# A change to a kernel

A Trainium2 kernel in raw Bass. Each change is traced through the code before it is run; then its result is given, and at the end why.

## The inputs

From the reference program:

~~~python
kernel_name = 'mk_dlrm_tower_d1_rec_r8_2d8ee4'
~~~

The reference program's inputs, by name, type and shape:

~~~text
dense_ctx: float32 [2048, 16]
ids: int32 [2048, 16]
tbl_0: float32 [12500, 16]
tbl_1: float32 [1250, 16]
tbl_2: float32 [1250, 16]
tbl_3: float32 [125000, 16]
tbl_4: float32 [1000, 16]
tbl_5: float32 [1250, 16]
tbl_6: float32 [12500, 16]
tbl_7: float32 [1000, 16]
tbl_8: float32 [12500, 16]
tbl_9: float32 [125000, 16]
tbl_10: float32 [1000, 16]
tbl_11: float32 [12500, 16]
tbl_12: float32 [1250, 16]
tbl_13: float32 [1000, 16]
tbl_14: float32 [125000, 16]
tbl_15: float32 [1000, 16]
r_x0: float32 [2048, 39, 16]
W_top1: float32 [272, 512]
b_top1: float32 [512]
W_top2: float32 [512, 256]
b_top2: float32 [256]
W_top3: float32 [256, 1]
L0_rec_w: float32 [16, 16, 16]
L0_rec_alpha: float32 [624, 16]
L0_rec_hv: float32 [16, 16, 1]
~~~

## The kernel

This version passes the check below.

~~~python
from contextlib import ExitStack
import concourse.bass as bass
from concourse import mybir
B, F, S, D, K = 2048, 39, 16, 16, 16
P = 128
HB = 256
NH = B // HB
CH = 2 * HB
NCH = B // CH
UNITS = 2 * ((F + 7) // 8)
BT = CH // P
NT = B // P
FT = (F + 7) // 8
HP = D // 2
QH = HP // 2
CW = 8
ZW = 2 * K
H1, H2 = 512, 256
VOCAB = [12500, 1250, 1250, 125000, 1000, 1250, 12500, 1000, 12500, 125000, 1000, 12500, 1250, 1000, 125000, 1000]
TP = 125
HOT = [12, 1, 2, 5, 4, 7, 10, 13, 15]
LATE, LATE_FROM = HOT[0], 2
N_FIRST = 4
KT = {f: VOCAB[f] // TP for f in HOT}
KT_AT = {f: sum(KT[g] for g in HOT[:n]) for n, f in enumerate(HOT)}
KT_ALL = sum(KT.values())
PACKS = [HOT[1:1 + N_FIRST], HOT[1 + N_FIRST:], [LATE]]
PACK_K = [sum(KT[f] for f in pack) for pack in PACKS]
SIZES = [(0, 4, 10), (4, 9, 8)]
assert all(KT[f] == size for lo, hi, size in SIZES for f in HOT[lo:hi])
SIZE_OF = {f: n for n, (lo, hi, _) in enumerate(SIZES) for f in HOT[lo:hi]}
SUMS = [[1, 2, 4, 5, LATE], [7, 10, 13, 15]]
SUM_RUNS = [[(0, 2, 2, 3), (4, 1, 1, 1)], [(0, 3, 1, 3), (3, 1, 1, 1)]]
SUM_W = 5 * D
def first_hot(n):
    return 0 if n >= LATE_FROM else 1
UH = FT
FILL_OF = [0, 0, 1, 1, 2]
FILL_UNITS = [[0, 1], [2, 3], [4]]
X_TILES = 3
UNIT_TILE = [0, 0, 1, 1, 2]
LAST_UNIT = [1, 3, 4]
TILE_LOADS = [1, 1, 2]
TILE_ROWS = [32, 32, 16]
X_ROWS = sum(TILE_ROWS)
NX = 5
NPROD = 3
NPLANE = 9
Y_TILES, QT = 4, 32
GATHERED = [[[f for f in fs if f not in HOT[first_hot(n):]] for fs in ([0, 1, 2, 3, 4, 5, 6], [7, 8, 9, 10, 11, 12, 13], [14, 15])] for n in range(NH)]
FILL_PACK = [max([p for p, pack in enumerate(PACKS[:2]) for f in pack if f < top]) for top in (7, 14, 16)]
def _windows():
    found = []
    for ft in range(FT):
        fs = range(8 * ft, min(8 * ft + 8, F))
        found.append(next((base, inner) for base in range(S * D) for inner in range(4, 9)
                          if all(0 <= 256 * f // F - (base + 13 * (f % 8 // 2) + inner * (f % 2))
                                 and (256 * f + 255) // F - (base + 13 * (f % 8 // 2) + inner * (f % 2)) < CW
                                 for f in fs)))
    return found
WINDOWS = _windows()
def window_start(f):
    base, inner = WINDOWS[f // 8]
    return base + 13 * (f % 8 // 2) + inner * (f % 2)
EC = max(window_start(f) for f in range(8 * FT)) + CW
AT_IDENT, AT_H_MASK, AT_K_MASK, AT_ROW = 0, P, 3 * P, 3 * P + K
N_CONSTS = AT_ROW + len(SIZES)
STEPS = UH * NH
BEFORE = -1
PLANES = {}
for _at, (_lo, _hi) in enumerate([(1, 1 + N_FIRST), (1 + N_FIRST, len(HOT))]):
    for _k in range(max(KT[f] for f in HOT[_lo:_hi])):
        PLANES.setdefault(BEFORE, []).append((0, _lo, min(_hi, sum(KT[f] > _k for f in HOT)), _k))
KEEPS = {}
FIRST_PICKS = 6
for _n in range(1, NH):
    _steps = range(1, 2) if _n == 1 else range(4, 7) if _n == 2 else range(7, 11) if _n == 3 else range(UH * (_n - 1) - 4, UH * (_n - 1) + 1)
    _most = max(KT.values())
    for _k in range(_most):
        PLANES.setdefault(_steps[_k * len(_steps) // _most], []).append((_n, first_hot(_n), sum(KT[f] > _k for f in HOT), _k))
    KEEPS[_steps[-1] + 2] = _n
ALL_PLANES = [plane for s in sorted(PLANES) for plane in PLANES[s]]
PLANE_AT = {(n, lo, k): at for at, (n, lo, hi, k) in enumerate(ALL_PLANES)}
PLANES_BY = {n: max(at for at, plane in enumerate(ALL_PLANES) if plane[0] == n) + 1 for n in range(NH)}
FIRST_PLANES = sum(lo == 1 for n, lo, hi, k in ALL_PLANES if n == 0)
def kept_at(n, p):
    return p + 1 if n == 0 else n + 2
PE_IDS = 4
JOBS = {BEFORE: [("ids", n, j) for n in range(2) for j in range(1, len(HOT), 2)]}
for _n in range(2, PE_IDS):
    for _j in range(0, len(HOT), 2):
        JOBS.setdefault(2 * _n - 3 + _j // 5, []).append(("ids", _n, _j))
FIRST_JOBS = (N_FIRST + 1) // 2
IDS_JOBS = len(HOT) // 2
for _n in range(NH):
    for _t, _job in [(0, ("l1", _n, 0)), (1, ("l1", _n, 1)), (2, ("l2", _n, 0)), (3, ("l2", _n, 1)), (4, ("l3", _n, 0))]:
        JOBS.setdefault(min(UH * (_n + 1) + _t, STEPS), []).append(_job)
for _s in range(STEPS):
    JOBS.get(_s, []).sort(key=lambda job: job[0] != "l3")
ALL_JOBS = [job for s in sorted(JOBS) for job in JOBS[s]]
JOB_AT = {job: n for n, job in enumerate(ALL_JOBS)}
def last_ids(n):
    return max(JOB_AT[job] for job in JOB_AT if job[:2] == ("ids", n))
IDS_REL = {UH * (n - 1) - 7: n for n in range(PE_IDS, NH)}
def x0_loads(tile):
    return sum(TILE_LOADS[was % X_TILES] for was in range(tile % NX, tile + 1, NX))
CB = 8
CW1, CX = H1 // CB, B // CB
def program(nc, t):
    fp32, bf16, fp16, i32 = mybir.dt.float32, mybir.dt.bfloat16, mybir.dt.float16, mybir.dt.int32
    ALU, ACT = mybir.AluOpType, mybir.ActivationFunctionType
    AX = mybir.AxisListType
    ctx = ExitStack()
    with ctx:
        def sb(name, shape, dt):
            return ctx.enter_context(nc.sbuf_tensor(name, shape, dt))
        def sem(name):
            return ctx.enter_context(nc.semaphore(name))
        banks = [ctx.enter_context(nc.psum_tensor(f"bank{n}", [P, 512], fp32)) for n in range(8)]
        win_bank, o_bank, z_bank, t_bank = banks[0:3], banks[3:5], banks[5], banks[6:8]
        consts = sb("consts", [P, N_CONSTS], fp32)
        ident = consts[:, AT_IDENT:AT_IDENT + P]
        h8_mask = consts[:, AT_H_MASK:AT_H_MASK + 2]
        h4_mask = sb("h4_mask", [P, 2], fp32)
        k_mask = consts[:, AT_K_MASK:AT_K_MASK + K]
        alpha = sb("alpha", [P, FT, K], fp32)
        row_of = sb("row_of", [P, len(SIZES)], fp32)
        id8 = sb("id8", [len(HOT), len(HOT)], fp32)
        alpha_r = sb("alpha_r", [P, 2, FT, K], fp32)
        alpha_p = sb("alpha_p", [P, FT, 3, 3 * K], bf16)
        w_hv = sb("w_hv", [P, 2, D + 1], fp32)
        v_dk = sb("v_dk", [P, 2, D], fp32)
        v_diag = sb("v_diag", [P, 2, 2 * P], fp32)
        m_w = sb("m_w", [P, UH, 2 * P], fp32)
        table = sb("table", [TP, KT_ALL, D], fp32)
        parts = sb("parts", [TP, KT_ALL, 3, D], bf16)
        ids_all = sb("ids_all", [P, NT, S], i32)
        ids_half = sb("ids_half", [len(HOT), B], fp16)
        pick = sb("pick", [len(HOT), len(HOT)], fp16)
        ids_b = sb("ids_b", [P, 2, len(HOT), HB], fp16)
        onehot = sb("onehot", [TP, NPLANE, len(HOT), HB], bf16)
        e = sb("e", [P, NT, EC], fp32)
        e_cols = sb("e_cols", [P, 2, 2, UH * P], fp32)
        x0 = sb("x0", [P, NX, HP * HB], fp32)
        warm = sb("warm", [P, 2], fp32)
        prod = sb("prod", [P, NPROD, HP * HB], fp32)
        spare = prod[:].rearrange("p a c -> p (a c)")
        n_win = FT * D // 2 * P // 2
        at_win = HP * HB
        windows_c = spare[:, at_win:at_win + n_win].bitcast(bf16).rearrange("p (g d c) -> p g d c", g=FT, d=D // 2)
        assert at_win + n_win <= NPROD * HP * HB
        late_rest = sb("late_rest", [TP, 2, KT[LATE], D], fp32)
        neg_ident = sb("neg_ident", [TP, TP], bf16)
        tower = sb("tower", [P, 10 * HB], fp32)
        h1 = tower[:, 0:4 * HB].rearrange("p (a c) -> p a c", a=H1 // P)
        h2 = tower[:, 4 * HB:6 * HB].rearrange("p (a c) -> p a c", a=H2 // P)
        z_t = tower[:, 6 * HB:10 * HB].rearrange("p (n a c) -> p n a c", n=2, a=2)
        ids_hot = tower[0:len(HOT), 0:B].bitcast(i32)
        ab_t = tower[:, 0:2 * FT * P].rearrange("p (s m) -> p s m", s=2)
        ctx_x = sb("ctx_x", [32 + D, B], fp32)
        ctx_w = sb("ctx_w", [32 + D, H1], fp32)
        w1_z = sb("w1_z", [P, 2, H1], fp32)
        w2 = sb("w2", [P, H1 // P, H2], fp32)
        b_w3 = sb("b_w3", [P, (H1 + 2 * H2) // P], fp32)
        b1, b2, w3 = b_w3[:, 0:H1 // P], b_w3[:, H1 // P:(H1 + H2) // P], b_w3[:, (H1 + H2) // P:]
        w3_col = sb("w3_col", [P, H2 // P, QT], fp32)
        y_rows = sb("y_rows", [P, 2, HB // Y_TILES], fp32)
        in_ids = sem("in_ids")
        in_ids_0 = sem("in_ids_0")
        in_ids_hot = sem("in_ids_hot")
        in_row = sem("in_row")
        in_id8 = sem("in_id8")
        ids_stored = sem("ids_stored")
        in_ids_b = {n: sem(f"in_ids_b_{n}") for n in range(PE_IDS, NH)}
        ids_rel = sem("ids_rel")
        w3_cleared = sem("w3_cleared")
        w3_set = sem("w3_set")
        pick_made = sem("pick_made")
        in_h4 = sem("in_h4")
        in_consts = sem("in_consts")
        in_w_hv = sem("in_w_hv")
        in_alpha = sem("in_alpha")
        in_win = [sem(f"in_win_{n}") for n in range(2)]
        in_table = [sem(f"in_table_{p}") for p in range(3)]
        in_tower = sem("in_tower")
        in_b_w3 = sem("in_b_w3")
        in_ctx = sem("in_ctx")
        in_x0 = [sem(f"in_x0_{slot}") for slot in range(NX)]
        gathered = [[sem(f"gathered_{n}_{j}") for j in range(3)] for n in range(NH)]
        y_stored = [sem(f"y_stored_{n}") for n in range(2)]
        warm_set = sem("warm_set")
        ids_cast = sem("ids_cast")
        padded = sem("padded")
        v_made = sem("v_made")
        v_spread = sem("v_spread")
        alpha_split = sem("alpha_split")
        alpha_rest = sem("alpha_rest")
        table_split = sem("table_split")
        neg_made = sem("neg_made")
        table_rest = sem("table_rest")
        late_left = sem("late_left")
        ab_summed = sem("ab_summed")
        alpha_cleared = sem("alpha_cleared")
        ab_t_kept = sem("ab_t_kept")
        m_summed = sem("m_summed")
        m_kept = sem("m_kept")
        hot_made = sem("hot_made")
        hot_used = sem("hot_used")
        rows_kept = sem("rows_kept")
        e_spread = sem("e_spread")
        win_turned = sem("win_turned")
        prod_made = sem("prod_made")
        z_summed = sem("z_summed")
        z_kept = sem("z_kept")
        t_filled = sem("t_filled")
        t_emptied = sem("t_emptied")
        N_TOWER_LOADS, N_CTX_LOADS = 2, 4
        block = ctx.enter_context(nc.Block())
        ab_bank, m_bank = [win_bank[1], win_bank[1], win_bank[2], win_bank[2], win_bank[2]], [z_bank, win_bank[2], win_bank[1]]
        ab_at, in_bank = [0, P, 0, P, 2 * P], [2, 2, 5, 5, 5]
        table_left = [[(0, 32, win_bank[1]), (32, PACK_K[0] - 32, win_bank[2])], [(0, PACK_K[1], z_bank)]]
        def fill_at(n, j):
            return 3 * n + j
        ids_rows = t["ids_half"].rearrange("s b -> (s b)")[0:len(HOT) * B].rearrange("(n f b) -> n f b", n=NH, b=HB)
        @block.sync
        def _(sp):
            def load_x0(tile):
                n, j = divmod(tile, X_TILES)
                row = n * X_ROWS + sum(TILE_ROWS[:j])
                if tile >= NX:
                    was_n, was_j = divmod(tile - NX, X_TILES)
                    sp.wait_ge(prod_made, was_n * UH + LAST_UNIT[was_j] + 1)
                loads = TILE_LOADS[j]
                for i in range(loads):
                    sp.dma_start(x0[i:P:loads, tile % NX, :], t["x0"][row:row + TILE_ROWS[j], :].unsqueeze(1).to_broadcast(
                        [TILE_ROWS[j], P // (TILE_ROWS[j] * loads), HP * HB])).then_inc(in_x0[tile % NX], 16)
            def load_table(p):
                for f in PACKS[p]:
                    rows = t[f"tbl_{f}"].rearrange("(r k) d -> r (k d)", r=TP)
                    for lo, hi in [(0, 112), (112, TP)]:
                        sp.dma_start(table[lo:hi, KT_AT[f]:KT_AT[f] + KT[f], :].rearrange("r k d -> r (k d)"), rows[lo:hi, :]
                                     ).then_inc(in_table[p], 16)
            def load_ids(n):
                sp.wait_ge(hot_made, PLANES_BY[n - 2])
                sp.dma_start(ids_b[:, n % 2, :, :].rearrange("p f b -> p (f b)"), ids_rows[n].rearrange("f b -> (f b)").unsqueeze(0)
                             .to_broadcast([P, len(HOT) * HB])).then_inc(in_ids_b[n], 16)
            def load_ctx():
                rows = t["w1_ctx"].rearrange("(r a) c -> r a c", a=CB)
                for at in (0, 32):
                    sp.dma_start(ctx_x[at:at + D, :].rearrange("r (a c) -> r a c", a=CB), rows[:, :, CW1:]).then_inc(in_ctx, 16)
                    sp.dma_start(ctx_w[at:at + D, :].rearrange("r (a c) -> r a c", a=CB), rows[:, :, 0:CW1]).then_inc(in_ctx, 16)
            def store_y(n):
                sp.wait_ge(t_emptied, JOB_AT["l3", n, 0] + 1)
                sp.dma_start(t["out"][n].rearrange("(q b) -> q b", q=Y_TILES), y_rows[0:P:QT, n % 2, :]).then_inc(y_stored[n % 2], 16)
            ids = t["ids"].rearrange("(t p) f -> p t f", p=P)
            sp.dma_start(ids_all[:, 0:2, :], ids[:, 0:2, :]).then_inc(in_ids_0, 16)
            load_x0(0)
            load_table(0)
            sp.dma_start(windows_c[:, 0:2], t["windows_c"][:, 0:2].bitcast(bf16)).then_inc(in_win[0], 16)
            load_table(1)
            sp.dma_start(windows_c[:, 2:], t["windows_c"][:, 2:].bitcast(bf16)).then_inc(in_win[1], 16)
            load_table(2)
            sp.wait_ge(gathered[0][0], 16 * 2 * len(GATHERED[0][0]))
            load_x0(1)
            sp.dma_start(ids_all[:, 2:, :], ids[:, 2:, :]).then_inc(in_ids, 16)
            load_x0(2)
            sp.wait_ge(gathered[0][1], 16 * 2 * len(GATHERED[0][1]))
            sp.dma_start(b_w3[:], t["b_w3"]).then_inc(in_b_w3, 16)
            sp.dma_start(w1_z[:], t["w1_z"].rearrange("(a p) n -> p a n", p=P)).then_inc(in_tower, 16)
            load_x0(3)
            load_ctx()
            sp.dma_start(w2[:], t["w2"].rearrange("(a p) n -> p a n", p=P)).then_inc(in_tower, 16)
            load_x0(4)
            sp.wait_ge(ids_cast, 2)
            sp.dma_start(ids_rows.rearrange("n f b -> f n b"), ids_half[:].rearrange("f (n b) -> f n b", b=HB)).then_inc(ids_stored, 16)
            sp.wait_ge(ids_stored, 16)
            for tile in range(NX, X_TILES * NH):
                if tile % X_TILES == 0 and PE_IDS - 1 <= tile // X_TILES < NH - 1:
                    load_ids(tile // X_TILES + 1)
                load_x0(tile)
                if tile >= 4 * X_TILES and tile % X_TILES == 0:
                    store_y(tile // X_TILES - 4)
            for n in range(NH - 4, NH):
                store_y(n)
            for n in range(2):
                sp.wait_ge(y_stored[n], 16 * NH // 2)
        @block.gpsimd
        def _(pool):
            pool.wait_ge(in_ids_0, 16)
            for n in range(NH):
                if n == 1:
                    pool.wait_ge(in_ids, 16)
                for j in range(3):
                    for f in GATHERED[n][j]:
                        for tile in range(2 * n, 2 * n + 2):
                            nc.gpsimd.indirect_dma_start(
                                out=e[:, tile, f * D:(f + 1) * D], out_offset=None, in_=t[f"tbl_{f}"][:, :],
                                in_offset=bass.IndirectOffsetOnAxis(ap=ids_all[:, tile, f:f + 1], axis=0)
                            ).then_inc(gathered[n][j], 16)
        @block.vector
        def _(dve):
            def make_plane(n, lo, hi, k):
                if k == 0 and n == 0 and lo == 1:
                    dve.wait_ge(t_emptied, FIRST_JOBS)
                elif k == 0 and n < PE_IDS:
                    dve.wait_ge(t_emptied, last_ids(n) + 1)
                elif k == 0:
                    dve.wait_ge(ids_rel, len(SIZES) * (n - PE_IDS + 1))
                at = PLANE_AT[n, lo, k]
                if at >= NPLANE:
                    dve.wait_ge(hot_used, at - NPLANE + 1)
                nc.vector.tensor_scalar(onehot[:, at % NPLANE, lo:hi, :], ids_b[0:TP, n % 2, lo:hi, :],
                                        float(k), None, ALU.is_equal).then_inc(hot_made, 1)
            def keep_rows(n, packs):
                dve.wait_ge(hot_used, FIRST_PLANES if (n, packs) == (0, [0]) else PLANES_BY[n])
                for p in packs:
                    for first, places, fields, apart in SUM_RUNS[p]:
                        if SUMS[p][first] == LATE and n < LATE_FROM:
                            continue
                        src = bass.AP(o_bank[p], first * D, [[512, P], [3 * SUM_W, 2], [fields * D, places], [1, fields * D], [SUM_W, 3]])
                        dst = bass.AP(e, 2 * n * EC + SUMS[p][first] * D, [[NT * EC, P], [EC, 2], [apart * D, places], [1, fields * D]])
                        made = nc.vector.tensor_reduce(dst, src, AX.X, ALU.add)
                made.then_inc(rows_kept, 1)
            def split_off(n):
                ks = slice(KT_AT[LATE], KT_AT[LATE] + KT[LATE])
                dve.wait_ge(table_split, 6 + n + 1)
                nc.vector.tensor_tensor(late_rest[:, n, :, :], table[:, ks, :] if n == 0 else late_rest[:, 0, :, :], parts[:, ks, n, :],
                                        ALU.subtract).then_inc(late_left, 1)
            nc.vector.memset(warm[:], 0.0).then_inc(warm_set, 1)
            nc.vector.memset(e[:, :, S * D:], 0.0).then_inc(padded, 1)
            nc.vector.memset(w3_col[:], 0.0).then_inc(w3_cleared, 1)
            nc.vector.memset(alpha_p[:], 0.0).then_inc(alpha_cleared, 1)
            dve.wait_ge(in_id8, 16)
            nc.vector.tensor_copy(pick[:], id8[:]).then_inc(pick_made, 1)
            dve.wait_ge(in_ids_hot, 16)
            nc.vector.tensor_scalar(ids_half[:, 0:HB], ids_hot[:, 0:HB], 2048.0, None, ALU.min).then_inc(ids_cast, 1)
            nc.vector.tensor_scalar(ids_half[:, HB:], ids_hot[:, HB:], 2048.0, None, ALU.min).then_inc(ids_cast, 1)
            dve.wait_ge(in_alpha, 16)
            dve.wait_ge(alpha_cleared, 1)
            for n in range(3):
                src = alpha[:] if n == 0 else alpha_r[:, n - 1, :, :]
                if n > 0:
                    dve.wait_ge(alpha_rest, n)
                nc.vector.tensor_copy(alpha_p[:, :, n, K:2 * K], src).then_inc(alpha_split, 1)
                if n < 2:
                    dve.wait_ge(alpha_split, n + 1)
                    nc.vector.tensor_tensor(alpha_r[:, n, :, :], src, alpha_p[:, :, n, K:2 * K], ALU.subtract).then_inc(alpha_rest, 1)
            for n, plane in enumerate(PLANES[BEFORE][:FIRST_PLANES]):
                make_plane(*plane)
                if n == 1:
                    dve.wait_ge(in_consts, 16)
                    nc.vector.tensor_scalar(neg_ident[:], ident[0:TP, 0:TP], -1.0, None, ALU.mult).then_inc(neg_made, 1)
            dve.wait_ge(v_made, 1)
            for a in range(2):
                made = nc.vector.tensor_tensor(
                    v_diag[:, a, :].rearrange("p (g k h) -> p g k h", g=HP, k=K),
                    v_dk[:, a, :].rearrange("p (g h) -> p g h", g=HP).unsqueeze(2).to_broadcast([P, HP, K, 2]),
                    k_mask.unsqueeze(1).unsqueeze(3).to_broadcast([P, HP, K, 2]), ALU.mult)
            made.then_inc(v_spread, 1)
            for n, plane in enumerate(PLANES[BEFORE][FIRST_PLANES:]):
                if n == 2:
                    keep_rows(0, [0])
                make_plane(*plane)
            def multiply(s):
                n, g = divmod(s, UH)
                tile = n * X_TILES + UNIT_TILE[g]
                j = FILL_OF[g]
                dve.wait_ge(in_x0[tile % NX], 16 * x0_loads(tile))
                dve.wait_ge(win_turned, fill_at(n, j) + 1)
                if s >= NPROD:
                    dve.wait_ge(z_summed, s - NPROD + 1)
                elif s == 1:
                    dve.wait_ge(ab_summed, FT - 1)
                elif s == 2:
                    dve.wait_ge(ab_summed, FT)
                at = FILL_UNITS[j].index(g) * HB
                nc.vector.tensor_tensor(
                    prod[:, s % NPROD, :].rearrange("p (q b) -> p q b", q=HP), x0[:, tile % NX, :].rearrange("p (q b) -> p q b", q=HP),
                    win_bank[j][:, at:at + HB].unsqueeze(1).to_broadcast([P, HP, HB]), ALU.mult).then_inc(prod_made, 1)
            for s in range(STEPS):
                if s in KEEPS:
                    keep_rows(KEEPS[s], [0, 1])
                multiply(s)
                if s in (0, 1):
                    split_off(s)
                if s == 1:
                    keep_rows(0, [1])
                for plane in PLANES.get(s, []):
                    make_plane(*plane)
                if s == 4:
                    dve.wait_ge(in_b_w3, 16)
                    dve.wait_ge(w3_cleared, 1)
                    nc.vector.tensor_copy(w3_col[:, :, 0:1], w3.unsqueeze(2)).then_inc(w3_set, 1)
        @block.scalar
        def _(act):
            def empty(job):
                kind, n, m = job
                src = t_bank[JOB_AT[job] % 2]
                act.wait_ge(t_filled, JOB_AT[job] + 1)
                if kind == "ids":
                    if n >= 2 and m == 0:
                        act.wait_ge(hot_made, PLANES_BY[n - 2])
                    hi = min(m + 2, len(HOT))
                    for row, (first, end, _) in enumerate(SIZES):
                        cols = range(max(m, first), min(hi, end))
                        if len(cols) > 0:
                            made = nc.scalar.activation(ids_b[0:TP, n % 2, cols[0]:cols[-1] + 1, :].rearrange("p f b -> p (f b)"),
                                                        src[0:TP, (cols[0] - m) * HB:(cols[-1] + 1 - m) * HB],
                                                        ACT.Identity, bias=row_of[0:TP, row:row + 1])
                elif kind == "l1":
                    for i in range(2):
                        block = m + 2 * i
                        made = nc.scalar.activation(h1[:, block, :], src[:, i * HB:(i + 1) * HB], ACT.Relu, bias=b1[:, block:block + 1])
                elif kind == "l2":
                    made = nc.scalar.activation(h2[:, m, :], src[:, 0:HB], ACT.Relu, bias=b2[:, m:m + 1])
                else:
                    if n >= 2:
                        act.wait_ge(y_stored[n % 2], 16 * (n // 2))
                    made = nc.scalar.copy(y_rows[:, n % 2, :], src[:, 0:HB // Y_TILES])
                made.then_inc(t_emptied, 1)
            def spread_e(n, j):
                act.wait_ge(rows_kept, kept_at(n, FILL_PACK[j]))
                for i in range(j + 1):
                    act.wait_ge(gathered[n][i], 16 * 2 * len(GATHERED[n][i]))
                if n >= 2:
                    act.wait_ge(win_turned, fill_at(n - 2, j) + 1)
                if n == 0 and j == 2:
                    act.wait_ge(padded, 1)
                for ft in range(2 * j, min(2 * j + 2, FT)):
                    base, inner = WINDOWS[ft]
                    for lo in range(2):
                        src = bass.AP(e, 2 * n * EC + base + inner * lo, [[NT * EC, P], [EC, 2], [13, 4], [0, 2], [1, CW]])
                        dst = bass.AP(e_cols, n % 2 * 2 * UH * P + ft * P + 2 * CW * lo,
                                      [[4 * UH * P, P], [UH * P, 2], [4 * CW, 4], [CW, 2], [1, CW]])
                        made = nc.scalar.copy(dst, src)
                made.then_inc(e_spread, 1)
            def take_row_off(n):
                act.wait_ge(in_ids_b[n], 16)
                for row, (lo, hi, _) in enumerate(SIZES):
                    ids = ids_b[0:TP, n % 2, max(lo, first_hot(n)):hi, :]
                    nc.scalar.activation(ids, ids, ACT.Identity, bias=row_of[0:TP, row:row + 1]).then_inc(ids_rel, 1)
            def keep_ab(ft):
                act.wait_ge(ab_summed, in_bank[ft])
                if ft == 0:
                    act.wait_ge(ids_cast, 2)
                src = ab_bank[ft][:, ab_at[ft]:ab_at[ft] + P].rearrange("p (s m c) -> p s m c", s=2, c=CW)
                for a in range(2):
                    made = nc.scalar.copy(ab_t[:, :, ft * P:(ft + 1) * P].rearrange("p s (m h c) -> p s m h c", h=2, c=CW)[:, a],
                                          src[:, a].unsqueeze(2).to_broadcast([P, 8, 2, CW]))
                made.then_inc(ab_t_kept, 1)
            def keep_part(p, n):
                at = KT_AT[PACKS[p][0]]
                if n == 0:
                    act.wait_ge(in_table[p], 16 * 2 * len(PACKS[p]))
                elif p == 2:
                    act.wait_ge(late_left, n)
                else:
                    act.wait_ge(table_rest, 2 * p + n)
                if n == 0 or p == 2:
                    made = nc.scalar.copy(parts[:, at:at + PACK_K[p], n, :], table[:, at:at + PACK_K[p], :] if n == 0 else late_rest[:, n - 1, :, :])
                else:
                    for k, rows, bank in table_left[p]:
                        made = nc.scalar.copy(parts[:, at + k:at + k + rows, n, :], bank[0:TP, 0:rows * D].rearrange("p (k d) -> p k d", d=D))
                made.then_inc(table_split, 1)
            def keep_z(n):
                act.wait_ge(z_summed, UH * (n + 1))
                nc.scalar.copy(z_t[:, n % 2, :, :].rearrange("p a c -> p (a c)"), z_bank[:]).then_inc(z_kept, 1)
            def cut_m(units, bank, mask):
                act.wait_ge(m_summed, units[-1] // 2 + 1)
                for h in range(2):
                    made = nc.scalar.activation(
                        m_w[:, units[0]:units[-1] + 1, :].rearrange("p u (a h) -> p (u a) h", h=2)[:, :, h],
                        bank[:, 0:len(units) * 2 * P].rearrange("p (a h) -> p a h", h=2)[:, :, h], ACT.Copy, scale=mask[:, h:h + 1])
                made.then_inc(m_kept, 1)
            act.dma_start(ids_hot, t["ids_t"][0:len(HOT), :]).then_inc(in_ids_hot, 16)
            act.dma_start(id8[:], t["consts"][0:len(HOT), 0:len(HOT)]).then_inc(in_id8, 16)
            act.dma_start(row_of[:], t["consts"][:, AT_ROW:AT_ROW + len(SIZES)]).then_inc(in_row, 16)
            act.dma_start(alpha[:], t["alpha"].rearrange("(g p) k -> p g k", p=P)).then_inc(in_alpha, 16)
            act.wait_ge(warm_set, 1)
            nc.scalar.activation(warm[:, 1:2], warm[:, 0:1], ACT.Identity)
            act.dma_start(w_hv[:], t["w_hv"].rearrange("(a p) h -> p a h", p=P)).then_inc(in_w_hv, 16)
            act.dma_start(consts[:], t["consts"]).then_inc(in_consts, 16)
            act.dma_start(h4_mask[:], t["consts"][0:P:2, AT_H_MASK:AT_H_MASK + 2].unsqueeze(0).to_broadcast([2, P // 2, 2])).then_inc(in_h4, 16)
            act.wait_ge(in_row, 16)
            for job in JOBS[BEFORE][:FIRST_JOBS + 1]:
                empty(job)
            keep_part(0, 0)
            empty(JOBS[BEFORE][IDS_JOBS - 1])
            keep_part(0, 1)
            keep_part(0, 2)
            act.wait_ge(in_w_hv, 16)
            for a in range(2):
                made = nc.scalar.activation(v_dk[:, a, :], w_hv[:, a, 0:D], ACT.Copy, scale=w_hv[:, a, D:D + 1])
            made.then_inc(v_made, 1)
            empty(JOBS[BEFORE][IDS_JOBS])
            keep_part(1, 0)
            spread_e(0, 0)
            keep_part(1, 1)
            keep_ab(0)
            keep_ab(1)
            keep_part(1, 2)
            for ft in range(2, FT):
                keep_ab(ft)
            act.wait_ge(in_consts, 16)
            act.wait_ge(in_h4, 16)
            cut_m([0, 1], m_bank[0], h4_mask[:])
            keep_part(2, 0)
            empty(JOBS[BEFORE][IDS_JOBS + 1])
            keep_part(2, 1)
            cut_m([2, 3], m_bank[1], h4_mask[:])
            cut_m([4], m_bank[2], h8_mask)
            for job in JOBS[BEFORE][IDS_JOBS + 2:]:
                empty(job)
            keep_part(2, 2)
            for s in range(STEPS):
                n, g = divmod(s, UH)
                if g == 0 and n > 0:
                    keep_z(n - 1)
                if g in (0, 2):
                    spread_e(n, FILL_OF[g + 2])
                elif g == 3 and n + 1 < NH:
                    spread_e(n + 1, 0)
                if s == UH:
                    act.wait_ge(in_b_w3, 16)
                for job in JOBS.get(s, []):
                    empty(job)
                if s in IDS_REL:
                    take_row_off(IDS_REL[s])
            keep_z(NH - 1)
            for job in JOBS[STEPS]:
                empty(job)
        @block.tensor
        def _(pe):
            def fill_t(job):
                kind, n, m = job
                at = JOB_AT[job]
                out = t_bank[at % 2]
                if at >= 2:
                    pe.wait_ge(t_emptied, at if kind == "l1" and m == 0 else at - 1)
                if kind == "ids":
                    pe.wait_ge(ids_cast, 1 if n == 0 else 2)
                    for f in range(m, min(m + 2, len(HOT))):
                        made = nc.tensor.matmul(out[0:TP, (f - m) * HB:(f - m + 1) * HB], pick[:, f:f + 1].to_broadcast([len(HOT), TP]),
                                                ids_half[:, n * HB:(n + 1) * HB], start=True, stop=True)
                elif kind == "l1":
                    if m == 0:
                        for block in range(H1 // P):
                            rows = slice(32 * (block % 2), 32 * (block % 2) + D)
                            nc.tensor.matmul(t_bank[(at + block) % 2][:, block // 2 * HB:(block // 2 + 1) * HB],
                                             ctx_w[rows, block * P:(block + 1) * P], ctx_x[rows, n * HB:(n + 1) * HB],
                                             start=block < 2, stop=False, skip_group_check=True)
                        pe.wait_ge(z_kept, n + 1)
                    for i in range(2):
                        w = slice((m + 2 * i) * P, (m + 2 * i + 1) * P)
                        for a in range(2):
                            made = nc.tensor.matmul(out[:, i * HB:(i + 1) * HB], w1_z[:, a, w], z_t[:, n % 2, a, :],
                                                    start=False, stop=a == 1, skip_group_check=True)
                elif kind == "l2":
                    for k in (0, 2, 1, 3):
                        if m == 0:
                            pe.wait_ge(t_emptied, JOB_AT["l1", n, k % 2] + 1)
                        made = nc.tensor.matmul(out[:, 0:HB], w2[:, k, m * P:(m + 1) * P], h1[:, k, :], start=k == 0, stop=k == 3)
                else:
                    yw = HB // Y_TILES
                    if n == 0:
                        pe.wait_ge(w3_set, 1)
                    for k in range(H2 // P):
                        pe.wait_ge(t_emptied, JOB_AT["l2", n, k] + 1)
                        for q in range(Y_TILES):
                            made = nc.tensor.matmul(out[q * QT:(q + 1) * QT, 0:yw], w3_col[:, k, :], h2[:, k, q * yw:(q + 1) * yw],
                                                    start=k == 0, stop=k == H2 // P - 1)
                made.then_inc(t_filled, 1)
            def pick_rows(n, lo, hi, k):
                pe.wait_ge(hot_made, PLANE_AT[n, lo, k] + 1)
                if k == 0 and n > 0:
                    pe.wait_ge(rows_kept, kept_at(n - 1, 1))
                if k == 0 and n == LATE_FROM:
                    pe.wait_ge(table_split, 9)
                for j in range(lo, hi):
                    f = HOT[j]
                    p = 0 if f in SUMS[0] else 1
                    at = SUMS[p].index(f)
                    for bt in range(2):
                        out = o_bank[p][:, bt * 3 * SUM_W:(bt + 1) * 3 * SUM_W].rearrange("p (s f d) -> p s f d", s=3, d=D)[:, :, at, :]
                        made = nc.tensor.matmul(out, onehot[:, PLANE_AT[n, lo, k] % NPLANE, j, bt * P:(bt + 1) * P],
                                                parts[:, KT_AT[f] + k, :, :],
                                                start=k == 0 and bt == 0 and f == next(g for g in HOT[lo:hi] if g in SUMS[p]), stop=k == KT[f] - 1, skip_group_check=True)
                made.then_inc(hot_used, 1)
            def rest_sums(p, n):
                at = KT_AT[PACKS[p][0]]
                pe.wait_ge(table_split, 3 * p + n + 1)
                for k, rows, bank in table_left[p]:
                    made = nc.tensor.matmul(bank[0:TP, 0:rows * D], neg_ident[:], parts[:, at + k:at + k + rows, n, :],
                                            start=False, stop=True, skip_group_check=True)
                made.then_inc(table_rest, 1)
            def all_rows(p):
                at = KT_AT[PACKS[p][0]]
                pe.wait_ge(in_table[p], 16 * 2 * len(PACKS[p]))
                for k, rows, bank in table_left[p]:
                    nc.tensor.matmul(bank[0:TP, 0:rows * D], ident[0:TP, 0:TP], table[:, at + k:at + k + rows, :],
                                     start=True, stop=False, skip_group_check=True)
            def turn_windows(n, j):
                pe.wait_ge(e_spread, fill_at(n, j) + 1)
                if n == 0 and j > 0:
                    pe.wait_ge(m_kept, 3 if j == 1 else 2)
                if n > 0:
                    pe.wait_ge(prod_made, UH * (n - 1) + FILL_UNITS[j][-1] + 1)
                for i, g in enumerate(FILL_UNITS[j]):
                    for bt in range(2):
                        if j < 2:
                            src = e_cols[:, n % 2, bt, 2 * j * P + i:(2 * j + 2) * P:2]
                        else:
                            src = e_cols[:, n % 2, bt, 4 * P:]
                        made = nc.tensor.transpose(win_bank[j][:, i * HB + bt * P:i * HB + (bt + 1) * P], src, ident)
                made.then_inc(win_turned, 1)
            def contract(s):
                n, g = divmod(s, UH)
                if g == 0 and n > 0:
                    pe.wait_ge(z_kept, n)
                if n == 0 and g in (0, 2, 4):
                    pe.wait_ge(m_kept, g // 2 + 1)
                pe.wait_ge(prod_made, s + 1)
                for hp in range(HP):
                    a, q = divmod(hp, QH)
                    made = nc.tensor.matmul(z_bank[q * ZW:(q + 1) * ZW, a * HB:(a + 1) * HB], m_w[:, g, hp * ZW:(hp + 1) * ZW],
                                            prod[:, s % NPROD, hp * HB:(hp + 1) * HB], start=g == 0 and a == 0, stop=g == UH - 1,
                                            skip_group_check=True)
                made.then_inc(z_summed, 1)
            def sum_ab(ft):
                for part in range(3):
                    for odd in range(2):
                        for q in range(QH):
                            made = nc.tensor.matmul(
                                ab_bank[ft][q * 2 * K:(q + 1) * 2 * K, ab_at[ft]:ab_at[ft] + P],
                                alpha_p[:, ft, part, (1 - odd) * K:(3 - odd) * K], windows_c[:, ft, 2 * q + odd, :],
                                start=part == 0 and odd == 0 and ab_at[ft] == 0, stop=part == 2 and odd == 1, skip_group_check=True)
                made.then_inc(ab_summed, 1)
            def sum_m(units, bank):
                for i, g in enumerate(units):
                    for a in range(2):
                        if g < 4:
                            w = ab_t[:, a, g // 2 * 2 * P + g % 2:(g // 2 + 1) * 2 * P:2]
                        else:
                            w = ab_t[:, a, 4 * P:]
                        made = nc.tensor.matmul(bank[:, i * 2 * P:(i + 1) * 2 * P], w, v_diag[:, a, :], start=a == 0, stop=a == 1)
                made.then_inc(m_summed, 1)
            pe.wait_ge(pick_made, 1)
            for job in JOBS[BEFORE][:FIRST_JOBS + 1]:
                fill_t(job)
            pe.wait_ge(in_consts, 16)
            all_rows(0)
            pe.wait_ge(neg_made, 1)
            fill_t(JOBS[BEFORE][IDS_JOBS - 1])
            rest_sums(0, 0)
            rest_sums(0, 1)
            fill_t(JOBS[BEFORE][IDS_JOBS])
            pe.wait_ge(table_split, 3)
            for plane in PLANES[BEFORE][:FIRST_PLANES]:
                pick_rows(*plane)
            all_rows(1)
            pe.wait_ge(in_win[0], 16)
            pe.wait_ge(alpha_split, 3)
            sum_ab(0)
            sum_ab(1)
            rest_sums(1, 0)
            turn_windows(0, 0)
            rest_sums(1, 1)
            pe.wait_ge(in_win[1], 16)
            for ft in range(2, FT):
                sum_ab(ft)
            fill_t(JOBS[BEFORE][IDS_JOBS + 1])
            pe.wait_ge(table_split, 6)
            for plane in PLANES[BEFORE][FIRST_PLANES:]:
                pick_rows(*plane)
            pe.wait_ge(v_spread, 1)
            sum_m([0, 1], m_bank[0])
            pe.wait_ge(ab_t_kept, FT)
            sum_m([2, 3], m_bank[1])
            sum_m([4], m_bank[2])
            for job in JOBS[BEFORE][IDS_JOBS + 2:]:
                fill_t(job)
            for s in range(STEPS):
                n, g = divmod(s, UH)
                if s == 1:
                    contract(0)
                    contract(1)
                    for plane in PLANES[1][:FIRST_PICKS]:
                        pick_rows(*plane)
                if g in (1, 3):
                    turn_windows(n, FILL_OF[g + 1])
                elif g == 4 and n + 1 < NH:
                    turn_windows(n + 1, 0)
                if s > 2:
                    contract(s - 1)
                for plane in PLANES.get(s - 1, [])[FIRST_PICKS if s == 2 else 0:] if s > 1 else []:
                    pick_rows(*plane)
                if s == UH:
                    pe.wait_ge(in_ctx, 16 * N_CTX_LOADS)
                    pe.wait_ge(in_tower, 16 * N_TOWER_LOADS)
                for job in JOBS.get(s, []):
                    fill_t(job)
            contract(STEPS - 1)
            for job in JOBS[STEPS]:
                fill_t(job)
def _constants():
    import numpy as np
    part = np.arange(P)
    windows_c = np.zeros((P, FT, D // 2, 2, 8, CW), np.uint16)
    for f in range(F):
        for g in range(256):
            j, d = divmod(g, D)
            windows_c[(f % 8) * 16 + j, f // 8, d // 2, d % 2, f % 8, (256 * f + g) // F - window_start(f)] = 0x3F80
    h_mask = ((part[:, None] // CW) % 2 == np.arange(2 * P)[None, :] % 2).astype(np.float32)
    k_mask = (part[:, None] % K == np.arange(K)[None, :]).astype(np.float32)
    first_row = -part[:, None] * np.array([size for _, _, size in SIZES], np.float32)
    return {"windows_c": windows_c.reshape(P, FT, D // 2, P),
            "consts": np.concatenate([np.eye(P, dtype=np.float32), h_mask, k_mask, first_row], axis=1, dtype=np.float32)}
def kernel(**inputs):
    import numpy as np
    import concourse.bacc as bacc
    from concourse.bass_utils import run_bass_kernel_spmd
    a = {name: np.asarray(value) for name, value in inputs.items()}
    w1 = a["W_top1"]
    x0 = np.concatenate([a["r_x0"], np.zeros((B, 8 * FT - F, D), np.float32)], axis=1)
    x0 = x0.reshape(2 * NCH, HB, FT, 8, HP, 2).transpose(0, 2, 3, 5, 4, 1)
    arrays = _constants()
    arrays.update({f"tbl_{f}": a[f"tbl_{f}"] for f in range(S)})
    arrays.update({
        "ids": a["ids"], "ids_t": a["ids"].T[HOT + [f for f in range(S) if f not in HOT]],
        "x0": x0.reshape(NCH * UNITS * 2 * CW, HP * HB),
        "alpha": np.concatenate([a["L0_rec_alpha"], np.zeros((P * FT - S * F, K), np.float32)]),
        "w_hv": np.concatenate([a["L0_rec_w"].transpose(2, 0, 1), a["L0_rec_hv"].transpose(1, 0, 2)], axis=2)
                .reshape(D // 2, 2, K, D + 1).transpose(1, 0, 2, 3).reshape(D * K, D + 1),
        "w1_z": w1[0:K * D].reshape(K, HP, 2, H1).transpose(1, 0, 2, 3).reshape(K * D, H1),
        "w1_ctx": np.concatenate([w1[K * D:].reshape(P, CW1), a["dense_ctx"].T.reshape(P, CX)], axis=1), "w2": a["W_top2"],
        "b_w3": np.concatenate([a["b_top1"].reshape(H1 // P, P), a["b_top2"].reshape(H2 // P, P),
                                a["W_top3"].reshape(H2 // P, P)]).T,
    })
    arrays = {f"{name}_dram": np.ascontiguousarray(value) for name, value in arrays.items()}
    nc = bacc.Bacc("TRN2", target_bir_lowering=False, num_devices=1)
    t = {name.removesuffix("_dram"): nc.dram_tensor(name, value.shape, mybir.dt.from_np(value.dtype), kind="ExternalInput").ap()
         for name, value in arrays.items()}
    t["ids_half"] = nc.dram_tensor("ids_half_dram", (S, B), mybir.dt.float16).ap()
    t["w1_ctx_parts"] = nc.dram_tensor("w1_ctx_parts_dram", (3, D, CB, CW1 + CX), mybir.dt.bfloat16).ap()
    out = nc.dram_tensor("out_dram", (B, 1), mybir.dt.float32, kind="ExternalOutput").ap()
    t["out"] = out.rearrange("(c b) o -> c (b o)", c=2 * NCH)
    program(nc, t)
    return run_bass_kernel_spmd(nc, [arrays], core_ids=[0]).results[0]["out_dram"]
~~~

## The check

Each version is built for the chip and then run in the instruction-level simulator with its race detector on. The run must end, and the outputs must be finite and agree with the reference within bounds. A version can fail by a data race, a semaphore race, a deadlock, NaN or inf, wrong values, a read of memory that it has not written, or a refusal by the build. The simulator fills memory that was never written with NaN and refuses most reads of bytes that still belong to an earlier tile.

## Change 1, to the kernel above

~~~diff
--- before.py
+++ after.py
@@ -44,7 +44,7 @@
 TILE_ROWS = [32, 32, 16]
 X_ROWS = sum(TILE_ROWS)
 NX = 5
-NPROD = 3
+NPROD = 4
 NPLANE = 9
 Y_TILES, QT = 4, 32
 GATHERED = [[[f for f in fs if f not in HOT[first_hot(n):]] for fs in ([0, 1, 2, 3, 4, 5, 6], [7, 8, 9, 10, 11, 12, 13], [14, 15])] for n in range(NH)]
@@ -93,14 +93,20 @@
 FIRST_JOBS = (N_FIRST + 1) // 2
 IDS_JOBS = len(HOT) // 2
 for _n in range(NH):
-    for _t, _job in [(0, ("l1", _n, 0)), (1, ("l1", _n, 1)), (2, ("l2", _n, 0)), (3, ("l2", _n, 1)), (4, ("l3", _n, 0))]:
+    for _t, _job in [(0, ("l1", _n, 0)), (1, ("l1", _n, 1)), (2, ("l2", _n, 0)), (4, ("l2", _n, 1)), (5, ("l3", _n, 0))]:
         JOBS.setdefault(min(UH * (_n + 1) + _t, STEPS), []).append(_job)
-for _s in range(STEPS):
-    JOBS.get(_s, []).sort(key=lambda job: job[0] != "l3")
+for _s in range(STEPS + 1):
+    JOBS.get(_s, []).sort(key=lambda job: (job[0] != "l3", job[1]))
 ALL_JOBS = [job for s in sorted(JOBS) for job in JOBS[s]]
 JOB_AT = {job: n for n, job in enumerate(ALL_JOBS)}
 def last_ids(n):
     return max(JOB_AT[job] for job in JOB_AT if job[:2] == ("ids", n))
+CONTRACTS = {1: [0, 1], 3: [2], 4: [3], 5: [4]}
+for _n in range(1, NH - 1):
+    CONTRACTS[UH * _n + 3] = [UH * _n, UH * _n + 1, UH * _n + 2]
+    CONTRACTS[UH * _n + 5] = [UH * _n + 3, UH * _n + 4]
+for _s in range(UH * (NH - 1), STEPS):
+    CONTRACTS[_s + 1] = [_s]
 IDS_REL = {UH * (n - 1) - 7: n for n in range(PE_IDS, NH)}
 def x0_loads(tile):
     return sum(TILE_LOADS[was % X_TILES] for was in range(tile % NX, tile + 1, NX))
@@ -526,8 +532,9 @@
                     empty(job)
                 if s in IDS_REL:
                     take_row_off(IDS_REL[s])
+            empty(JOBS[STEPS][0])
             keep_z(NH - 1)
-            for job in JOBS[STEPS]:
+            for job in JOBS[STEPS][1:]:
                 empty(job)
         @block.tensor
         def _(pe):
@@ -682,25 +689,37 @@
             for s in range(STEPS):
                 n, g = divmod(s, UH)
                 if s == 1:
-                    contract(0)
-                    contract(1)
+                    for unit in CONTRACTS[1]:
+                        contract(unit)
                     for plane in PLANES[1][:FIRST_PICKS]:
                         pick_rows(*plane)
                 if g in (1, 3):
                     turn_windows(n, FILL_OF[g + 1])
                 elif g == 4 and n + 1 < NH:
                     turn_windows(n + 1, 0)
-                if s > 2:
-                    contract(s - 1)
-                for plane in PLANES.get(s - 1, [])[FIRST_PICKS if s == 2 else 0:] if s > 1 else []:
-                    pick_rows(*plane)
+                planes = PLANES.get(s - 1, [])[FIRST_PICKS if s == 2 else 0:] if s > 1 else []
+                if g == 0:
+                    for plane in planes:
+                        pick_rows(*plane)
+                for job in JOBS.get(s, []):
+                    if job[0] == "l3":
+                        fill_t(job)
+                if s > 1:
+                    for unit in CONTRACTS.get(s, []):
+                        contract(unit)
+                if g > 0:
+                    for plane in planes:
+                        pick_rows(*plane)
                 if s == UH:
                     pe.wait_ge(in_ctx, 16 * N_CTX_LOADS)
                     pe.wait_ge(in_tower, 16 * N_TOWER_LOADS)
                 for job in JOBS.get(s, []):
-                    fill_t(job)
-            contract(STEPS - 1)
-            for job in JOBS[STEPS]:
+                    if job[0] != "l3":
+                        fill_t(job)
+            fill_t(JOBS[STEPS][0])
+            for unit in CONTRACTS[STEPS]:
+                contract(unit)
+            for job in JOBS[STEPS][1:]:
                 fill_t(job)
 def _constants():
     import numpy as np
~~~

### Trace

1. The hunks, in order.
- `NPROD = 4`: `prod` gains a slot. This touches `s % NPROD`, the wait `s >= NPROD`, and `windows_c`, which lives inside `prod`.
- Job times: `("l2", n, 1)` moves to offset 4 and `("l3", n, 0)` to offset 5. The sort now covers `range(STEPS + 1)` with key `(job[0] != "l3", job[1])`. This alters `JOB_AT`, the `t_bank` parity, and the values waited for on `t_filled` and `t_emptied`.
- `CONTRACTS`: a table of which units PE contracts at which step.
- ScalarE tail: `empty(JOBS[STEPS][0])` before `keep_z(NH - 1)`, then `[1:]`.
- PE loop: l3 fills come before the contracts, picks come before or after them depending on `g`, and the tail has the same `[0]` and `[1:]` split.

2. Does `prod` still fit? The slot is `HP * HB * 4` = 8192 bytes.
- `EC` comes from `WINDOWS[4]`. Field 33 fixes its start at 216 and the first base that works is 209 with inner 7, so `EC` = 209 + 39 + 7 + 8 = 263.
- consts 1608, h4_mask 8, alpha 320, row_of 8, id8 36, alpha_r 640, alpha_p 1440, w_hv 136, v_dk 128, v_diag 2048, m_w 5120: 11492.
- table 80·64 = 5120, parts 7680, ids_all 1024, ids_half 4096, pick 18, ids_b 9216, onehot 41472: running 80118.
- e 16·263·4 = 16832, e_cols 10240, x0 40960, warm 8, prod 32768: running 180926.
- late_rest 1280, neg_ident 250, tower 10240, ctx_x 8192, ctx_w 2048, w1_z 4096, w2 4096, b_w3 32, w3_col 256, y_rows 512: total 211928.
- The Trainium skill's SBUF page gives about 208 KiB usable. That leaves about 900 bytes, and rounding the few odd sizes up to 32 bytes costs under 200. The sum fits, narrowly.

3. Does the new slot arrangement disturb `windows_c`? `at_win` = 2048 floats and `n_win` = 2560 floats, so it covers floats 2048 to 4607: slot 1 (ft 0 to 3) and the start of slot 2 (ft 4). `s == 1` waits `ab_summed >= 4` and `s == 2` waits for 5. Step 3 now writes slot 3, floats 6144 to 8191, which nothing shares. Step 4 reuses slot 0 after `z_summed >= 1`. No overlap is left unguarded.

4. Can the batched contracts starve `multiply`? `multiply(s)` waits `z_summed >= s - 3`.
- First half: units 0 and 1 at PE step 1, then 2, 3, 4 at steps 3, 4, 5.
- Units 5, 6, 7 run at step 8 and need `prod_made >= 8`. `multiply(7)` needs `z_summed >= 4`, met at step 4 by unit 3.
- Units 8 and 9 at step 10 need `multiply(9)`, which waits for 6, met at step 8.
- Units 10 to 12 at step 13 need `multiply(12)`, which waits for 9, met at step 10.
- Last half: unit 35 at step 36, and so on to unit 39 in `CONTRACTS[40]`.
Every unit from 0 to 39 appears once and in order, and the `z_summed` supply keeps ahead.

5. Do the picks and keeps still turn? `KEEPS[12]` = 3 makes VectorE wait for planes of steps up to 10, picked by PE at step 11. At that step PE has no contract, and `turn_windows(2, 0)` and `(2, 1)` need, beside their `e_spread` waits, only earlier `prod_made`. At `g == 0` the picks of step `s - 1` precede the contracts, and those planes were made after `multiply(s - 1)`, which does not need the pending contracts. No cycle appears here.

6. Mid-run jobs, with n = 1. l1 falls at steps 10 and 11, l2 at 12 and 14, l3 at 15. `JOBS[15]` holds `("l3", 1, 0)` and `("l1", 2, 0)`, sorted with l3 first. PE fills l3(1) before contracting 13 and 14; its wait is on l2(1, 1), emptied at ScalarE step 14. ScalarE at step 15 first runs `keep_z(2)`, which needs `z_summed >= 15`; PE reaches that after the l3 fill without needing that l3's emptying. Then l1(2, 0) waits for `z_kept >= 3`. The steady state advances. `h1` and `h2` are reused only after the l2 and l3 of the older half, which the job order puts earlier.

7. What does `JOBS[STEPS]` hold? For n = 6, `UH * 7 + 5` = 40, so `("l3", 6, 0)` is placed at 40; its other jobs fall at 35, 36, 37, 39. For n = 7, `min(40 + t, 40)` = 40 for all five: `("l1", 7, 0)`, `("l1", 7, 1)`, `("l2", 7, 0)`, `("l2", 7, 1)`, `("l3", 7, 0)`. The old sort stopped before step 40; `range(STEPS + 1)` includes it.

8. What order does the new key give? l3(6) maps to `(False, 6)`, l3(7) to `(False, 7)`, and the four l1 and l2 jobs of 7 to `(True, 7)`. The sorted list is l3(6), l3(7), l1(7,0), l1(7,1), l2(7,0), l2(7,1). `ALL_JOBS` follows it. With l3(6) at index A, l3(7) is A + 1, l1 are A + 2 and A + 3, and l2 are A + 4 and A + 5.

9. Does any wait make that order fatal? The PE tail runs `fill_t(JOBS[STEPS][0])`, which is l3(6), then `contract(39)`, then `fill_t` of l3(7). There, for k = 0, `pe.wait_ge(t_emptied, JOB_AT["l2", n, k] + 1)` asks for `t_emptied >= A + 5`.
`t_emptied` is raised only by `made.then_inc(t_emptied, 1)` in `empty`, once per job in list order. After l3(6) it is A + 1. ScalarE's next job is l3(7), whose `act.wait_ge(t_filled, JOB_AT[job] + 1)` needs `t_filled >= A + 2`. PE would raise that only at the end of the very `fill_t` that is waiting. l1(7) and l2(7) are issued behind it on the same PE stream. PE waits for ScalarE and ScalarE for PE, with no other incrementer.

10. Side effects: SP's `store_y(7)` also waits for `t_emptied >= A + 2`, so it stalls as well. `y_stored` for n = 6 completes. Nothing releases PE.

11. Ranking: space fits by about a kilobyte, slot aliasing closes through the `ab_summed` waits, and the contract schedule holds. The sort at step 40 puts l3 of the last half ahead of the l1 and l2 it consumes, and the wait on the later l2 index cannot be met on any schedule. The forecast is a deadlock at the tail.

Verdict before the run: it deadlocks (chance of passing: 3 in 100).

### Result

The version deadlocked.

~~~text
DeadlockException: Deadlock detected!
simulate(): machine quiescent with 40 timeline(s) still parked — deadlock:
  Core 0: ACT waits for PE, PE waits for ACT.
  Core 0: ACT is stuck at I-1314 (EventSemaphore, just before kernel.py:425): t_filled (Sem181) is 53 and must be >= 54. PE I-3677 (Matmult, kernel.py:577) would add 1, but comes 7 instructions after I-3669, whe
~~~

## Trying a fix

Step 9 found this. With 18 ids jobs and 34 others before step 40, A is 52: ACT's `t_filled` 53 against 54 is A + 1 against A + 2 at l3(7). PE's reason is cut off. The sort key must keep l3(7) behind its own l1 and l2.

~~~diff
--- before.py
+++ after.py
@@ -97,5 +97,5 @@
         JOBS.setdefault(min(UH * (_n + 1) + _t, STEPS), []).append(_job)
 for _s in range(STEPS + 1):
-    JOBS.get(_s, []).sort(key=lambda job: (job[0] != "l3", job[1]))
+    JOBS.get(_s, []).sort(key=lambda job: job[1])
 ALL_JOBS = [job for s in sorted(JOBS) for job in JOBS[s]]
 JOB_AT = {job: n for n, job in enumerate(ALL_JOBS)}
~~~

A stable sort by half gives l3(6), then l1, l1, l2, l2, l3 of half 7, so each fill follows the emptyings it awaits. Earlier steps keep their order, because mixed ones already have the older l3 first. The tail's index 0 remains l3(6), and l1(7, 0) at index 53 waits for `t_emptied >= 53`, which `empty` supplies before `keep_z(7)`. A race the deadlock hid is the remaining risk, but the slot and bank waits appear sound. Chance of passing: 90 in 100.

The patched version passed the check.

The pass confirms that the list order was the whole fault the check could reach, with `NPROD = 4`, the later l2 and l3 and the `CONTRACTS` table all kept; the patched version was not run on a chip. The patch cures the fault and gives up nothing of the change. The `PE` and ScalarE tail splits were not tested alone, so none of those hunks is proven by itself.

## Why change 1 failed

The deciding rule comes from the code: a semaphore wait cannot be met when the increments that it needs stand behind another engine's wait, and that wait can be ended only by work behind the first one. Before the change the sort stopped short of step 40, so half 7 kept its appended order. The Trainium skill's page on debugging hangs lists unsatisfiable semaphore waits as a cause of hangs, so a chip would hang too.

The trace in hindsight. The forecast was right, and steps 8 and 9 decided it. The failing run stopped at the tail, which supports the contract schedule of steps 4 to 6. The pass of the patched version, which keeps `NPROD = 4`, confirms that the buffers of step 2 fit in the build.

To carry over. When a sort or key is extended to a clamped last step, list the jobs that land in it and check that each comes after the jobs whose completion it waits for, in the order that both engines will follow.
